# A change to a kernel

A Trainium2 kernel in raw Bass. Each change is traced through the code before it is run; then its result is given, and at the end why.

## The inputs

From the reference program:

~~~python
kernel_name = 'mk_decoder_postln_d1_seqx_r4_29e252'
~~~

The reference program's inputs, by name, type and shape:

~~~text
x: float32 [16, 256, 512]
ctx_2048: float32 [16, 256, 512]
L0_attn_Wq: float32 [512, 512]
L0_attn_bq: float32 [512]
L0_attn_Wk: float32 [512, 512]
L0_attn_bk: float32 [512]
L0_attn_Wv: float32 [512, 512]
L0_attn_bv: float32 [512]
L0_attn_Wo: float32 [512, 512]
L0_attn_bo: float32 [512]
L0_xattn_time_decay: float32 [512]
L0_xattn_time_first: float32 [512]
L0_ffn_W_gate: float32 [16, 512]
L0_ffn_W_qkv: float32 [1536, 512]
~~~

## The kernel

This version passes the check below. Parts that the changes do not touch are left out, as marked.

~~~python
import concourse.bass as bass
from concourse import mybir
from collections import namedtuple
from contextlib import ExitStack
NB, S, D = 16, 256, 512
NH, HD = 16, 32
P = 128
CC = D // P
TT = S // P
NG = 4
HG = NH // NG
VW = 2 * HD
SCALE = float(HD) ** -0.5
# ... lines 14 to 20 stand in the diff
PF_JOBS, PF_X2, PF_Q, PF_K, PF_V = 7, 0, 1, 3, 5
A_JOBS, A_M, A_OT = 8, (0, 1, 3, 5), (2, 4, 6, 7)
A_M_FIRST, A_OT_FIRST = (0, 1, 2, 4), (3, 5, 6, 7)
F_JOBS, F_KT, F_M = 5, 0, (1, 2, 3, 4)
F_LINKS, F_LINK_K3, F_LINK_PICKED = 25, 11, 15
A_LINKS, W_LINKS = 5, 1
TILES = 3 * NG
W_JOBS, W_X1J, W_YJ, W_X2J, W_GATE, W_GATE_T = 7, 0, 2, 4, 5, 6
CONSTS = 2
LAST = NB - 1
Rec = namedtuple("Rec", "max e1 e2 d key ev val y")
def build(nc, x_d, xT_d, ctxT_d, weights_d, gate_d, ch_bias_d, row_bias_d, decay_d, first_d, out_d):
    f32, f32r, bf16 = mybir.dt.float32, mybir.dt.float32r, mybir.dt.bfloat16
    ALU, ACT, AX = mybir.AluOpType, mybir.ActivationFunctionType, mybir.AxisListType
    V, A, T, G = nc.vector, nc.scalar, nc.tensor, nc.gpsimd
    ctx = ExitStack()
    with ctx:
        def sb(name, shape, dt=f32):
            return ctx.enter_context(nc.sbuf_tensor(name, shape, dt))
# ... lines 40 to 45 left out
        def sem(name):
            return ctx.enter_context(nc.semaphore(name))
# ... lines 48 to 53 left out
        HC = CC // 2
        behind = NH * S * 4 * (NG - 1) // NG
        half, longer = HC * S * 4, (HC * (S + 1) * 4 + 31) // 32 * 32
        k_stack, far_max, far_e2, far_d, far_e1, far_key, w_key, w_e1 = overlaid(
            "k_stack_region", NH * S * 4, ("k_stack", [P, NH, S], f32r, 0),
            ("far_max", [P, HC, S + 1], f32, 0), ("far_e2", [P, HC, S + 1], f32, longer),
            ("far_d", [P, HC, S], f32, 2 * longer), ("far_e1", [P, HC, S], f32, 2 * longer + half),
            ("far_key", [P, HC, S], f32, 2 * longer + 2 * half),
# ... lines 62 to 70 left out
        k_hi, far_ev, far_y = overlaid("k_hi_region", CC * S * 4, ("k_hi", [P, CC, S], f32r, 0),
                                       ("far_ev", [P, HC, S], f32, 0), ("far_y", [P, HC, S], f32, half))
# ... lines 73 to 76 left out
        xa = sb("xa", [P, TT, D])
# ... lines 78 to 135 left out
        load_w = [[sem(f"load_w{w}_{c}") for c in range(CC if w < W_O else 1)] for w in range(NW)]
        load_b, x0_hi, x0_lo, gate_split = sem("load_b"), sem("x0_hi"), sem("x0_lo"), sem("gate_split")
        load_c, load_xr, load_xa = sem("load_c"), sem("load_xr"), sem("load_xa")
        load_v = [sem(f"load_v{i}") for i in range(2)]
        load_far = [sem(f"load_far{i}") for i in range(2)]
        w_split_hi, w_split_lo, w_split_late = sem("w_split_hi"), sem("w_split_lo"), sem("w_split_late")
        consts, zero_done = sem("consts"), sem("zero_done")
        xt_hi_ready, xt_ready, xa_ready = sem("xt_hi_ready"), sem("xt_ready"), sem("xa_ready")
        a_job, a_free, f_job, f_free = sem("a_job"), sem("a_free"), sem("f_job"), sem("f_free")
        pa_job, pa_free, pf_job, pf_free = sem("pa_job"), sem("pa_free"), sem("pf_job"), sem("pf_free")
        pa_hi, pf_hi, ot_hi, x2_hi = sem("pa_hi"), sem("pf_hi"), sem("ot_hi"), sem("x2_hi")
        a_sq, a_max, f_sq, f_max = sem("a_sq"), sem("a_max"), sem("f_sq"), sem("f_max")
        a_mhi, f_mhi = sem("a_mhi"), sem("f_mhi")
        a_sk, a_exp, f_sk, f_exp = sem("a_sk"), sem("a_exp"), sem("f_sk"), sem("f_exp")
        a_pv, a_och, f_pv, f_och = sem("a_pv"), sem("a_och"), sem("f_pv"), sem("f_och")
        a_po, a_norm, f_po, f_norm = sem("a_po"), sem("a_norm"), sem("f_po"), sem("f_norm")
        a_stk = [sem(f"a_stk{g}") for g in range(NG)]
        f_stk = [sem(f"f_stk{g}") for g in range(NG)]
        a_mrow = [sem(f"a_mrow{g}") for g in range(NG)]
        f_mrow = [sem(f"f_mrow{g}") for g in range(NG)]
# ... lines 156 to 162 stand in the diff
        g_ready, g_summed = sem("g_ready"), sem("g_summed")
        stored = sem("stored")
        dve_a, dve_w, dve_f, dve_once = sem("dve_a"), sem("dve_w"), sem("dve_f"), sem("dve_once")
        pool_w, pool_once, act_once = sem("pool_w"), sem("pool_once"), sem("act_once")
        pool_ln = [sem(f"pool_ln{n}") for n in range(3)]
        ln_biased = sem("ln_biased")
        def raw(w, c):
            return w_raw[:, w, c, :]
        def first_batch(b):
            return isinstance(b, int) and b == 0
        def max_job(b, g):
            return (A_M_FIRST if first_batch(b) else A_M)[g]
        def out_job(b, g):
            return (A_OT_FIRST if first_batch(b) else A_OT)[g]
        def is_last(b):
            return isinstance(b, int) and b == LAST
        near = Rec(w_max, w_e1, w_e2, w_d, w_key, w_ev, w_val, w_y)
        far = Rec(far_max, far_e1, far_e2, far_d, far_key, far_ev, far_val, far_y)
        def is_far(b, c):
            return is_last(b) and c >= HC
        def rec(b, c):
            return far if is_far(b, c) else near
        def half_bank(b, half):
            return pp if is_last(b) and half == 1 else pw
# ... lines 187 to 196 left out
        def wait(eng, s, value):
            if not isinstance(value, int) or value > 0:
                eng.wait_ge(s, value)
        class Chain:
# ... lines 201 to 205 left out
            def wait(self):
                self.eng.wait_ge(self.s, self.base + self.n)
            def link(self, ins):
                self.mark(ins)
                self.wait()
# ... lines 211 to 216 left out
        def _(sp):
            def load_xr_of(b, stk, count):
                for g in range(NG):
                    wait(sp, stk[g], count)
# ... lines 221 to 224 left out
            def stack_max(b, g, job, s_mhi, s_free, mrow):
                wait(sp, s_mhi, NG * b + g + 1)
                for part in range(2):
                    if part:
                        wait(sp, s_free, job + 1)
# ... lines 230 to 232 left out
            def load_ctx(b, c):
                if is_far(b, c):
                    wait(sp, pa_free, PA_JOBS * (b + 1))
                elif c >= HC:
                    wait(sp, w_den, 2 * (CC * b + c - HC + 1))
                s_load = (load_far if is_far(b, c) else load_v)[c % HC]
                sp.dma_start(rec(b, c).val[:, c % HC, :], ctxT_d[b, P * c:P * (c + 1)]).then_inc(s_load, 16)
            def store(b):
                wait(sp, x3_ready, b + 1)
                sp.dma_start(out_d[b].rearrange("(c p) d -> p c d", p=P), xb[:]).then_inc(stored, 16)
            def q_stacks(b, jobs, job, s_free, groups, s_used, used, stk):
                if jobs is not None:
                    wait(sp, s_free, jobs * b + job + 2)
                for g in groups:
                    if s_used is not None:
                        wait(sp, s_used, used + 3 * (g + 1))
                    for lo, src in ((0, q_hi), (HD, q_hi), (2 * HD, q_lo)):
                        stack(q_stack, lo, src, g, stk[g])
            def k_stacks(b, groups):
                if groups[0] == 0:
                    wait(sp, pa_hi, 4 * b + PA_K + 2)
                if groups[0] == NG - 1:
                    wait(sp, w_ones, b + 1)
                for g in groups:
                    stack(k_stack, 0, k_hi, g, a_stk[g])
                    stack(k_stack, 2 * HD, k_hi, g, a_stk[g])
                    if g == 0:
                        wait(sp, pa_free, PA_JOBS * b + PA_K + 2)
# ... lines 261 to 264 left out
            def load_x(b):
                wait(sp, x2_ready, b)
                sp.dma_start(xa[:], x_d[b].rearrange("(c p) d -> p c d", p=P)).then_inc(load_xa, 16)
# ... lines 268 to 271 left out
            def iteration(t, last=False):
# ... lines 273 to 285 left out
                wait(sp, dve_f, F_LINKS * b + F_LINK_PICKED)
# ... lines 287 to 349 left out
        def _(pe):
            def products(out, lhs, rhs, middle=None, at=CC // 2, each=None):
                for c in range(CC):
                    if each is not None:
                        each(c)
                    if middle is not None and c == at:
# ... lines 356 to 365 left out
            def channels_out(bank, w, pair, middle=None, each=None):
                for i in range(2):
                    if middle is not None and i == 1:
# ... lines 369 to 376 left out
            def scores_sq(b, g, tiles, stk, per, key, s_sq, s_max):
                if tiles[0] == 0:
                    pe.wait_ge(stk[g], per * (b + 1))
                for i in tiles:
# ... lines 381 to 384 left out
                    if i == 0:
                        for k in range(HG):
                            h = HG * g + k
                            T.matmul(out[:, P * k:P * (k + 1)], q_stack[0:3 * HD, h, 0:P], key(h, 0, P, 3 * HD),
                                     start=(k == 0), stop=False, skip_group_check=True)
                        mm = mask(out[:].rearrange("p (h k) -> p h k", h=HG), mask_qk, HG)
                    else:
                        for k in range(2):
                            h = HG * g + 2 * (i - 1) + k
                            T.matmul(out[:, S * k:S * (k + 1)], q_stack[0:3 * HD, h, P:S], key(h, 0, S, 3 * HD),
# ... lines 395 to 397 left out
            def max_transpose(s_max, count, s_before, before, s_job):
                pe.wait_ge(s_max, count)
                wait(pe, s_before, before)
                T.transpose(pt[0:HG * TT, 0:P], neg_max[:].rearrange("p h c -> p (h c)"),
                            ident[:]).then_inc(s_job, 1)
            def scores_sk(b, g, tiles, mrow, key, s_sk, s_exp, shared):
# ... lines 404 to 406 left out
                for i in tiles:
# ... lines 408 to 411 left out
                    if shared:
                        h = HG * g + (2 * i if i < 2 else 0)
                        heads, lo, q = (2, 0, slice(0, S)) if i < 2 else (HG, P, slice(P, S))
                        T.matmul(out[:].rearrange("p (h q) -> p h q", h=heads), key(h, lo, P, rows),
                                 q_stack[0:rows, h:h + heads, q], start=True, stop=False, skip_group_check=True)
                    elif i < 2:
                        for k in range(2):
                            h = HG * g + 2 * i + k
                            T.matmul(out[:, S * k:S * (k + 1)], key(h, 0, P, rows), q_stack[0:rows, h, :],
                                     start=(k == 0), stop=False, skip_group_check=True)
                    else:
                        for k in range(HG):
                            h = HG * g + k
                            T.matmul(out[:, P * k:P * (k + 1)], key(h, P, P, rows), q_stack[0:rows, h, P:S],
# ... lines 426 to 453 left out
            def out_transpose(b, g):
                pe.wait_ge(a_norm, NG * b + g + 1)
                wait(pe, a_free, A_JOBS * b + out_job(b, g))
# ... lines 457 to 459 left out
            def turn_half(bank, src, half):
                for i in range(HC):
                    for c in range(TT):
                        ch = P * (HC * half + i)
                        mm = T.transpose(bank[:, S * i + P * c:S * i + P * (c + 1)], src[:, c, ch:ch + P], ident[:])
                return mm
            def x1_transpose(b, half):
                pe.wait_ge(x1_ready, b + 1)
                if half_bank(b, half) is pw:
                    wait(pe, w_free, W_JOBS * b + W_X1J + half)
                turn_half(half_bank(b, half), xa, half).then_inc(w_job, 1)
            def x2_transpose(b):
                pe.wait_ge(x2_ready, b + 1)
                pe.wait_ge(w_free, W_JOBS * b + W_X2J)
                turn_half(pw, x2_of(b), 0).then_inc(w_job, 1)
                pe.wait_ge(pa_free, values_done(b + 1))
                turn_half(pp, x2_of(b), 1).then_inc(pf_job, 1)
            def y_transpose(b, half):
                pe.wait_ge(w_yr, CC * b + HC * (half + 1))
                pe.wait_ge(w_free, W_JOBS * b + (W_YJ if half_bank(b, half) is pp else W_YJ + half))
                src, bank = rec(b, HC * half).y, half_bank(b, half)
                for c in range(TT):
                    for i in range(HC):
                        at = HC * P * c + P * i
                        mm = T.transpose(bank[:, at:at + P], src[:, i, P * c:P * (c + 1)], ident[:])
                mm.then_inc(w_job, 1)
# ... lines 486 to 492 left out
            def project_a(b, job, middle=None):
# ... lines 494 to 511 left out
                else:
                    if job == PA_Q:
                        pe.wait_ge(xt_ready, b + 1)
                    if job == PA_WO:
                        wait(pe, pf_free, PF_JOBS * b)
# ... lines 517 to 519 left out
                    elif job != PA_WO:
                        wait(pe, pa_free, PA_JOBS * b + job)
# ... lines 522 to 531 left out
            def project_f(b, job, middle=None):
                if job == PF_Q:
                    pe.wait_ge(w_free, W_JOBS * b + W_X2J + 1)
                weight_split(b, W_FQ if job < PF_K else W_FK if job < PF_V else W_FV)
                bank = bank_f(b, job)
                if bank is po and job == PF_Q + 1:
# ... lines 538 to 546 left out
            def key_transpose(b, s_before, before):
                pe.wait_ge(dve_f, F_LINKS * b + F_LINK_K3)
                wait(pe, s_before, before)
# ... lines 550 to 553 left out
            def gate_logits(b):
                pe.wait_ge(w_free, W_JOBS * b + W_GATE)
                products(pw[0:NH, 0:S], lambda c: (gate_hi[:, c, :], gate_lo[:, c, :]), tokens(0, S)).then_inc(w_job, 1)
            def gate_transpose(b):
                pe.wait_ge(w_free, W_JOBS * b + W_GATE_T)
                for c in range(TT):
                    mm = T.transpose(pw[:, P * c:P * (c + 1)], logit_t[:, P * c:P * (c + 1)], ident[:])
                mm.then_inc(w_job, 1)
# ... lines 562 to 569 left out
            def max_a(b, g, s_before=None, before=0):
                if s_before is None:
                    s_before, before = a_free, A_JOBS * b + max_job(b, g)
                max_transpose(a_max, TILES * b + 3 * (g + 1), s_before, before, a_job)
            def max_f(b, g, s_before=None, before=0):
                if s_before is None:
# ... lines 576 to 585 left out
            def iteration(t, last=False):
# ... lines 587 to 592 left out
                y_transpose(b, 1)
                pe.wait_ge(pa_free, values_done(t))
                wait(pe, f_norm, NG * b)
                wait(pe, a_norm, NG * t)
# ... lines 597 to 626 left out
                wait(pe, a_max, TILES * a_done)
# ... lines 628 to 632 left out
                wait(pe, a_exp, TILES * a_done)
# ... lines 634 to 636 left out
                wait(pe, f_free, F_JOBS * b + F_M[0] + 1)
                out_transpose(t, 3)
                sq_f(b, 1, 2)
                wait(pe, a_norm, NG * a_done)
# ... lines 641 to 653 left out
                x1_transpose(t, 0)
# ... lines 655 to 663 left out
                x1_transpose(t, 1)
# ... lines 665 to 671 left out
                wait(pe, f_max, TILES * t)
                wait(pe, a_max, TILES * (t + 1))
                sq_a(t + 1, 0, 0, 1, 2)
                turn_f(b, 3)
                def between():
                    y_transpose(t, 0)
# ... lines 678 to 685 left out
            def opening():
# ... lines 687 to 692 left out
                pe.wait_ge(w_ones, 1)
# ... lines 694 to 708 left out
                    values_a(0, g)
                turn_a(0, NG - 1)
                out_transpose(0, NG - 1)
                project_a(0, PA_WO)
                project_a(0, PA_WO + 1)
                project_a(1, PA_Q)
                x1_transpose(0, 0)
                project_a(1, PA_Q + 1)
                x1_transpose(0, 1)
                project_a(1, PA_K)
                project_a(1, PA_K + 1)
                project_a(1, PA_V)
                pe.wait_ge(a_max, TILES)
                sq_a(1, 0, 0, 1, 2)
                max_a(1, 0)
                pe.wait_ge(a_exp, TILES)
                sk_a(1, 0, 0, 1)
                y_transpose(0, 0)
# ... lines 727 to 737 stand in the diff
                sq_f(b, 3, 2)
                max_f(b, 3)
                values_f(b, 2)
# ... lines 741 to 750 stand in the diff
                gate_logits(b)
                project_f(b, PF_Q + 1)
                gate_transpose(b)
                project_f(b, PF_K)
                project_f(b, PF_K + 1)
                project_f(b, PF_V)
                key_transpose(b, a_free, A_JOBS * NB)
                pe.wait_ge(f_free, F_JOBS * b + F_KT + 1)
                sq_f(b, 0, 0, 1, 2)
                project_f(b, PF_V + 1)
                max_f(b, 0)
                sq_f(b, 1, 0, 1, 2)
                for g in range(NG):
                    sk_f(b, g, 0, 1)
                    if g:
                        turn_f(b, g - 1)
                    if g + 1 < NG:
                        max_f(b, g + 1)
# ... lines 769 to 784 left out
        def _(act):
            def split_hi(w, *chunks):
                for c in chunks or range(CC):
                    act.wait_ge(load_w[w][c if w < W_O else 0], 16)
                    A.activation(w_hi[:, w, c, :], raw(w, c), ACT.Copy).then_inc(w_split_hi, 1)
            def exps(b, g, tiles, s_sk, s_exp):
                for i in tiles:
# ... lines 792 to 797 left out
                    A.activation(dst, sk[n % 2][:], ACT.Exp, scale=SCALE).then_inc(s_exp, 1)
# ... lines 799 to 802 left out
            def value_copy(b, g, s_pv, s_och):
                act.wait_ge(s_pv, NG * b + g + 1)
                A.activation(o_ch[:].rearrange("p h q -> p (h q)"), po[:], ACT.Copy).then_inc(s_och, 1)
# ... lines 806 to 809 left out
            def out_hi(b, g):
# ... lines 811 to 814 left out
                A.activation(k_hi[:, g, :], pt[:, 0:S], ACT.Identity, bias=ch_bias[:, 2, g:g + 1])\
                    .then_inc(ot_hi, 1)
            def row_hi(job, s_job, s_read, read, s_mhi):
                act.wait_ge(s_job, job + 1)
                wait(act, s_read, read)
                A.activation(max_rows[:, 0, :], pt[0:HG * TT, 0:P], ACT.Copy).then_inc(s_mhi, 1)
# ... lines 821 to 824 left out
            def row_hi_f(b, g, s_read=None, read=0):
                if g:
                    s_read, read = f_mrow[g - 1], 32 * (b + 1)
                row_hi(F_JOBS * b + F_M[g], f_job, s_read, read, f_mhi)
            def carry_exps(b, c):
                i = c % HC
                if i == 0:
                    act.wait_ge(w_even, HC * b + c // HC + 1)
                else:
                    act.wait_ge(w_free, W_JOBS * b + W_X1J + c // HC + 1)
                w = rec(b, c)
                A.activation(w.e2[:, i, 1:S + 1], w.d[:, i, :], ACT.Relu, scale=-1.0)
                A.activation(w.e1[:, i, :], w.d[:, i, :], ACT.Relu)
                A.activation(w.d[:, i, :], w.d[:, i, :], ACT.Relu, scale=-1.0, bias=now_cap[:, c:c + 1])\
                    .then_inc(w_relu, 1)
                act.wait_ge(w_relu, CC * b + c + 1)
                A.activation(w.e2[:, i, 1:S + 1], w.e2[:, i, 1:S + 1], ACT.Exp, scale=-1.0).then_inc(w_first, 1)
                A.activation(w.e1[:, i, :], w.e1[:, i, :], ACT.Exp, scale=-1.0).then_inc(w_carry, 1)
# ... lines 843 to 848 stand in the diff
                wait(act, pa_job, PA_JOBS * (b - 1) + PA_WO)
                A.activation(xt_hi[:], x_raw[:], ACT.Copy).then_inc(xt_hi_ready, 1)
            def qk_hi(b, job):
                which, n = (0, job - PA_Q) if job < PA_K else (1, job - PA_K)
                dst = (q_hi, k_hi)[which]
                act.wait_ge(pa_job, PA_JOBS * b + job + 1)
                for i in range(2):
                    c = 2 * n + i
                    e = A.activation(dst[:, c, :], bank_of(b, job)[:, S * i:S * (i + 1)], ACT.Identity,
                                     bias=ch_bias[:, which, c:c + 1])
                e.then_inc(pa_hi, 1)
            def value_out(b, c):
                act.wait_ge(pa_job, PA_JOBS * b + PA_V + c + 1)
                if first_batch(b) and c == 0:
                    act.wait_ge(pa_free, PA_V)
                bank = bank_of(b, PA_V + c)
                A.activation(v_a[:, c, :, 0:HD], bank[:].rearrange("p (h d) -> p h d", h=NH), ACT.Copy)\
                    .then_inc(pa_free, 1)
            def fq_hi(b, n):
                act.wait_ge(pf_job, PF_JOBS * b + PF_Q + n + 1)
                A.activation(q_hi[:, 2 * n:2 * n + 2, :].rearrange("p c t -> p (c t)"), bank_f(b, PF_Q + n)[:], ACT.Copy)\
                    .then_inc(pf_hi, 1)
            def gate_sums(b):
                act.wait_ge(g_ready, b + 1)
                for c in range(TT):
                    e = A.activation(g_exp[:, c, :], logit[:, c, :], ACT.Exp, bias=g_nmax[:, c:c + 1],
                                     accum_out=g_sum[:, c:c + 1])
                e.then_inc(g_summed, 1)
            def third_norm(b):
                act.wait_ge(ln_biased, b + 1)
                x = x2_of(b)
                for c in range(TT):
                    e = A.activation(x[:, c, :], x[:, c, :], ACT.Identity, scale=rstd[:, 2, c:c + 1],
# ... lines 882 to 888 left out
            def iteration(t, last=False):
# ... lines 890 to 916 left out
                exps_f(b, 0, 2)
                if not last:
                    x_split_hi(t + 1)
                out_hi(t, 3)
                copy_f(b, 0)
                row_hi_f(b, 1)
                exps_f(b, 1, 0, 1)
                exps_f(b, 1, 2)
                if last:
                    return
                qk_hi(t + 1, PA_Q)
                copy_f(b, 1)
                row_hi_f(b, 2)
                qk_hi(t + 1, PA_Q + 1)
                carry_exps(t, 0)
                exps_f(b, 2, 0, 1)
                carry_exps(t, 1)
                now_exps(t, 0)
# ... lines 935 to 944 stand in the diff
                copy_f(b, 3)
                carry_exps(t, 3)
# ... lines 947 to 953 stand in the diff
                    act.wait_ge(s_job, count)
                    A.activation(xt_hi[:, HC * half:HC * (half + 1), :].rearrange("p c t -> p (c t)"), bank[:],
                                 ACT.Copy).then_inc(x2_hi, 1)
            def load_weight(w):
                act.dma_start(w_raw[:, w, :, :], weights_d[w].rearrange("c p d -> p c d")).then_inc(load_w[w][0], 16)
            def opening():
                act.wait_ge(load_xr, 16)
                for c in range(CC):
                    A.activation(xt_hi[:, c, :], x_raw[:, c, :], ACT.Copy)\
                        .then_inc(x0_hi if c < CC - 1 else xt_hi_ready, 1)
                split_hi(W_Q)
                act.wait_ge(load_c, 16 * 4)
                split_hi(W_K, 0, 1)
                qk_hi(0, PA_Q)
                split_hi(W_K, 2, 3)
                qk_hi(0, PA_Q + 1)
                split_hi(W_V, 0, 1)
                qk_hi(0, PA_K)
                split_hi(W_V, 2, 3)
                qk_hi(0, PA_K + 1)
                A.activation(gate_hi[:], gate, ACT.Copy).then_inc(gate_split, 1)
                A.activation(decay[:], decay[:], ACT.Exp).then_inc(act_once, 1)
                act.wait_ge(act_once, 1)
                A.activation(decay[:], decay[:], ACT.Copy, scale=-1.0).then_inc(act_once, 1)
# ... lines 978 to 995 left out
                exps_a(0, 2, 2)
                out_hi(0, 1)
                split_hi(W_O, 2, 3)
                copy_a(0, 2)
                load_weight(W_FV)
                exps_a(0, 3, 0, 1)
                exps_a(0, 3, 2)
                out_hi(0, 2)
                copy_a(0, 3)
                x_split_hi(1)
                out_hi(0, 3)
                split_hi(W_FQ)
                split_hi(W_FK)
                qk_hi(1, PA_Q)
                act.wait_ge(dve_once, 3)
                carry_exps(0, 0)
                qk_hi(1, PA_Q + 1)
                carry_exps(0, 1)
# ... lines 1014 to 1027 stand in the diff
                row_hi_f(b, 2)
                copy_f(b, 1)
                carry_exps(LAST, 0)
                carry_exps(LAST, 1)
                now_exps(LAST, 0)
                exps_f(b, 2, 0, 1)
# ... lines 1034 to 1045 stand in the diff
                third_norm(b)
                act.wait_ge(x3_ready, b + 1)
                act.dma_start(out_d[b].rearrange("(c p) d -> p c d", p=P), xb[:]).then_inc(stored, 16)
                b = LAST
                fq_hi(b, 0)
                fq_hi(b, 1)
                gate_sums(b)
                row_hi_f(b, 0, f_mrow[NG - 1], 32 * b)
                exps_f(b, 0, 0, 1)
                row_hi_f(b, 1)
                exps_f(b, 0, 2)
                copy_f(b, 0)
                exps_f(b, 1, 0, 1)
                row_hi_f(b, 2)
                exps_f(b, 1, 2)
                copy_f(b, 1)
                exps_f(b, 2, 0, 1)
                row_hi_f(b, 3)
                exps_f(b, 2, 2)
# ... lines 1065 to 1076 left out
        def _(dve):
            def split_lo(w, *chunks):
                for c in chunks or range(CC):
                    dve.wait_ge(w_split_hi, CC * w + c + 1)
                    V.tensor_tensor(w_lo[:, w, c, :], raw(w, c), w_hi[:, w, c, :].bitcast(f32),
                                    ALU.subtract).then_inc(w_split_lo, 1)
# ... lines 1083 to 1092 left out
            def rows(b, g, s_mhi, s_free):
                dve.wait_ge(s_mhi, NG * b + g + 1)
                V.tensor_tensor(max_rows[:, 1, :], pt[0:HG * TT, 0:P], max_rows[:, 0, :].bitcast(f32),
                                ALU.subtract).then_inc(s_free, 1)
# ... lines 1097 to 1102 left out
            def rows_f(b, g):
                rows(b, g, f_mhi, f_free)
            def normalise(ch, b, g, s_po, s_norm):
                dve.wait_ge(s_po, NG * b + g + 1)
                o = po[:].rearrange("p (n d) -> p n d", d=VW)
                ch.link(V.reciprocal(o_rec[:], o[:, :, HD]))
                last_op = V.tensor_tensor(o_tok[:].rearrange("p c (h d) -> p (c h) d", h=HG), o[:, :, 0:HD],
                                          o_rec[:].unsqueeze(2).to_broadcast([P, TT * HG, HD]), ALU.mult)
# ... lines 1111 to 1119 left out
            def ln_apply(n, b, src, dst, ready):
                dve.wait_ge(ln_rstd[n], b + 1)
                for c in range(TT):
                    i = V.tensor_scalar(dst[:, c, :], src[:, c, :], meanvar[:, n, c, 0:1], rstd[:, n, c:c + 1],
                                        ALU.subtract, ALU.mult)
                i.then_inc(ready, 1)
            def recurrence_start(b, c):
                i, w = c % HC, rec(b, c)
                k = half_bank(b, c // HC)[:, S * i:S * (i + 1)]
                dve.wait_ge(w_job, W_JOBS * b + W_X1J + c // HC + 1)
                if c >= HC and not is_far(b, c):
                    dve.wait_ge(w_den, 2 * (CC * b + c - HC + 1))
                V.tensor_tensor_scan(w.max[:, i, 1:S + 1], decay[:, c:c + 1].to_broadcast([P, S]), k,
                                     START_MAX, ALU.add, ALU.max).then_inc(w_pp, 1)
                V.memset(w.d[:, i, 0:1], -START_MAX)
                dve.wait_ge(w_pp, CC * b + c + 1)
                delta = V.scalar_tensor_tensor(w.d[:, i, 1:S], k[:, 1:S], decay[:, c:c + 1], w.max[:, i, 1:S],
                                               ALU.subtract, ALU.subtract)
                delta.then_inc(w_free if i == HC - 1 else w_even, 1)
            def sums(b, c):
                i, w = c % HC, rec(b, c)
                dve.wait_ge(w_carry, CC * b + c + 1)
                dve.wait_ge(w_evr, CC * b + c + 1)
                V.tensor_tensor_scan(w.e2[:, i, 1:S + 1], w.e1[:, i, :], w.e2[:, i, 1:S + 1], 0.0,
                                     ALU.mult, ALU.add)
# ... lines 1145 to 1158 stand in the diff
            def second_norm(b):
                if not is_last(b):
                    wait(dve, stored, 16 * b)
                ln_apply(1, b, xa, x2_of(b), x2_ready)
            def x2_split_lo(b, half):
                dve.wait_ge(x2_hi, 2 * b + half + 1)
                part = slice(HC * half, HC * (half + 1))
                bank, s_free = ((pw, w_free), (pp, pf_free))[half]
                V.tensor_tensor(xt_lo[:, part, :].rearrange("p c t -> p (c t)"), bank[:],
                                xt_hi[:, part, :].rearrange("p c t -> p (c t)").bitcast(f32), ALU.subtract)\
                    .then_inc(s_free, 1)
            def qk_lo(b, job):
                which, n = (0, job - PA_Q) if job < PA_K else (1, job - PA_K)
                hi, lo = (q_hi, k_hi)[which], (q_lo, k_lo)[which]
                dve.wait_ge(pa_hi, 4 * b + job + 1)
                for i in range(2):
                    c = 2 * n + i
                    o = V.scalar_tensor_tensor(lo[:, c, :], bank_of(b, job)[:, S * i:S * (i + 1)], ch_bias[:, which, c:c + 1],
                                               hi[:, c, :].bitcast(f32), ALU.add, ALU.subtract)
                o.then_inc(pa_free, 1)
            def fq_lo(b, n):
                dve.wait_ge(pf_hi, 2 * b + n + 1)
                V.tensor_tensor(q_lo[:, 2 * n:2 * n + 2, :].rearrange("p c t -> p (c t)"), bank_f(b, PF_Q + n)[:],
                                q_hi[:, 2 * n:2 * n + 2, :].rearrange("p c t -> p (c t)").bitcast(f32),
                                ALU.subtract).then_inc(pf_free, 1)
            def out_lo(b, g):
                dve.wait_ge(ot_hi, NG * b + g + 1)
                V.scalar_tensor_tensor(k_lo[:, g, :], pt[:, 0:S], ch_bias[:, 2, g:g + 1],
                                       k_hi[:, g, :].bitcast(f32), ALU.add, ALU.subtract).then_inc(a_free, 1)
# ... lines 1188 to 1191 left out
            def first_residual(b, c):
# ... lines 1193 to 1195 left out
                V.tensor_tensor(xa[:, c, :], pp[:], xa[:, c, :], ALU.add).then_inc(pa_free, 1)
            def first_stats(ch, b):
                dve.wait_ge(pa_free, PA_JOBS * (b + 1))
                ln_stats(ch, 0, xa)
            def gate_out(b):
                dve.wait_ge(w_job, W_JOBS * b + W_GATE + 1)
                V.tensor_copy(logit_t[0:NH, :], pw[0:NH, 0:S]).then_inc(w_free, 1)
            def gating(ch, b):
                dve.wait_ge(w_job, W_JOBS * b + W_GATE_T + 1)
                V.tensor_copy(logit[:], pw[:, 0:TT * P].rearrange("p (c h) -> p c h", c=TT)[:, :, 0:NH]).then_inc(w_free, 1)
                dve.wait_ge(w_free, W_JOBS * (b + 1))
                ch.mark(V.tensor_reduce(g_max, logit[:], AX.X, ALU.max))
                V.tensor_reduce(g_nmax, logit[:], AX.X, ALU.max, negate=True).then_inc(g_ready, 1)
                ch.wait()
                ch.link(V.tensor_tensor(g_eq[:], logit[:], g_max.unsqueeze(2).to_broadcast([P, TT, NH]),
                                        ALU.is_equal))
                ch.link(V.tensor_tensor(g_rank[:], g_eq[:], rank[:].unsqueeze(1).to_broadcast([P, TT, NH]),
                                        ALU.mult))
# ... lines 1214 to 1216 left out
            def gate_value(ch, b):
                assert ch.n == F_LINK_K3
                dve.wait_ge(g_summed, b + 1)
                ch.link(V.reciprocal(g_val[:], g_sum[:]))
            def pick(ch, b, job, c, dst):
                dve.wait_ge(pf_job, PF_JOBS * b + job + c + 1)
                V.tensor_tensor(picked, bank_f(b, job + c)[:].rearrange("p (h d) -> p h d", h=NH),
                                g_ind[:, c, :].unsqueeze(2).to_broadcast([P, NH, HD]), ALU.mult).then_inc(pf_free, 1)
                dve.wait_ge(pf_free, PF_JOBS * b + job + c + 1)
                ch.link(V.tensor_reduce(dst[:, c, :], picked.rearrange("p h d -> p d h"), AX.X, ALU.add))
            def pick_key(ch, b, c):
                pick(ch, b, PF_K, c, k_sel)
                ch.link(V.tensor_copy(k3[:, c, 0:3:2, :], k_sel[:, c, :].unsqueeze(1).to_broadcast([P, 2, HD])))
                ch.link(V.tensor_tensor(k3[:, c, 1, :], k_sel[:, c, :], k3[:, c, 0, :].bitcast(f32), ALU.subtract))
            def pick_value(ch, b, c):
                pick(ch, b, PF_V, c, v_sel)
                ch.link(V.tensor_scalar(v_f[:, c, 0:HD], v_sel[:, c, :], g_val[:, c:c + 1], None, ALU.mult))
            def third_residual(ch, b, g):
                normalise(ch, b, g, f_po, f_norm)
                dve.wait_ge(f_norm, NG * b + g + 1)
                cols = slice(P * g, P * (g + 1))
                x = x2_of(b)[:, :, cols]
                ch.link(V.tensor_tensor(x, x, o_tok[:], ALU.add))
            def iteration(t, last=False):
                b = t - 1
                cha = Chain(dve, dve_a, A_LINKS, t)
                chf, chy = Chain(dve, dve_f, F_LINKS, b), Chain(dve, dve_w, W_LINKS, b)
# ... lines 1244 to 1250 left out
                second_norm(b)
# ... lines 1252 to 1262 left out
                gating(chf, b)
# ... lines 1264 to 1266 left out
                pick_key(chf, b, 0)
                normalise_a(cha, t, 2)
                pick_key(chf, b, 1)
# ... lines 1270 to 1272 left out
                assert chf.n == F_LINK_K3
                maxima_f(b, 0)
                gate_value(chf, b)
                pick_value(chf, b, 0)
                rows_f(b, 0)
                normalise_a(cha, t, 3)
                pick_value(chf, b, 1)
                assert chf.n == F_LINK_PICKED + 1
                maxima_f(b, 1)
                out_lo(t, 3)
                rows_f(b, 1)
                first_residual(t, 0)
                third_residual(chf, b, 0)
# ... lines 1286 to 1289 left out
                ln_apply(0, t, xa, xa, x1_ready)
                maxima_f(b, 2, 2)
                if last:
                    return chf
                qk_lo(t + 1, PA_Q)
                recurrence_start(t, 0)
                rows_f(b, 2)
                recurrence_start(t, 1)
                third_residual(chf, b, 1)
# ... lines 1299 to 1304 left out
                rows_f(b, 3)
# ... lines 1306 to 1308 left out
                third_residual(chf, b, 2)
# ... lines 1310 to 1317 left out
                third_residual(chf, b, 3)
                ln_stats(chf, 2, xb)
                chf.close()
# ... lines 1321 to 1330 left out
            V.memset(now_high[:], NOW_HIGH)
            V.memset(minus_one, -1.0)
            V.memset(minus_half, -0.5).then_inc(consts, 1)
            def opening():
                cha = Chain(dve, dve_a, A_LINKS, 0)
                for c in range(CC):
# ... lines 1337 to 1340 left out
                    V.tensor_tensor(xt_lo[:, c, :], x_raw[:, c, :], xt_hi[:, c, :].bitcast(f32), ALU.subtract)\
# ... lines 1342 to 1353 left out
                V.tensor_tensor(gate_lo[:], gate, gate_hi[:].bitcast(f32), ALU.subtract)
                dve.wait_ge(act_once, 2)
                V.tensor_tensor(now_cap[:], first[:], decay[:], ALU.add).then_inc(dve_once, 1)
                dve.wait_ge(dve_once, 2)
                V.tensor_scalar(now_cap[:], now_cap[:], -1.0, NOW_HIGH, ALU.mult, ALU.add).then_inc(dve_once, 1)
# ... lines 1359 to 1382 left out
                ln_apply(0, 0, xa, xa, x1_ready)
# ... lines 1384 to 1386 left out
                qk_lo(1, PA_Q + 1)
                sums(0, 0)
                sums(0, 1)
                recurrence_start(0, 2)
                qk_lo(1, PA_K)
                divide(0, 0)
                qk_lo(1, PA_K + 1)
                divide(0, 1)
                recurrence_start(0, 3)
                sums(0, 2)
                maxima_a(1, 0, 0, 1)
                maxima_a(1, 0, 2)
                rows_a(1, 0)
                sums(0, 3)
                divide(0, 2)
                second_residual(0, 0)
            def ending(chf):
                b = LAST - 1
# ... lines 1405 to 1412 stand in the diff
                sums(LAST, 0)
                sums(LAST, 1)
                maxima_f(b, 3, 0, 1)
                divide(LAST, 0)
                sums(LAST, 2)
                maxima_f(b, 3, 2)
                rows_f(b, 3)
                divide(LAST, 1)
                sums(LAST, 3)
                third_residual(chf, b, 2)
# ... lines 1423 to 1436 stand in the diff
                fq_lo(b, 0)
                gate_out(b)
                fq_lo(b, 1)
                gating(chf, b)
                pick_key(chf, b, 0)
                pick_key(chf, b, 1)
                dve.wait_ge(f_job, F_JOBS * b + F_KT + 1)
                V.tensor_copy(kf_stack[0:3 * HD, :], pt[0:3 * HD, 0:S]).then_inc(f_free, 1)
                maxima_f(b, 0)
                gate_value(chf, b)
                pick_value(chf, b, 0)
                rows_f(b, 0)
                maxima_f(b, 1)
                pick_value(chf, b, 1)
                rows_f(b, 1)
                maxima_f(b, 2)
                third_residual(chf, b, 0)
                rows_f(b, 2)
                maxima_f(b, 3)
                third_residual(chf, b, 1)
                rows_f(b, 3)
                third_residual(chf, b, 2)
                third_residual(chf, b, 3)
                ln_stats(chf, 2, x_last)
                chf.close()
# ... lines 1462 to 1467 left out
        def _(pool):
            def inverse_std(b, n):
                pool.wait_ge(ln_stat[n], b + 1)
                G.tensor_tensor(var_eps[:, n, :], meanvar[:, n, :, 1], eps[:], ALU.add).then_inc(pool_ln[n], 1)
                pool.wait_ge(pool_ln[n], 2 * b + 1 if n == 2 else b + 1)
                G.tensor_tensor(rstd[:, n, :], var_eps[:, n, :], minus_half, ALU.pow).then_inc(ln_rstd[n], 1)
            def third_bias(b):
                G.tensor_tensor(neg_mean, meanvar[:, 2, :, 0], minus_one, ALU.mult).then_inc(pool_ln[2], 1)
                pool.wait_ge(pool_ln[2], 2 * (b + 1))
                pool.wait_ge(ln_rstd[2], b + 1)
                G.tensor_tensor(ln_bias, neg_mean, rstd[:, 2, :], ALU.mult).then_inc(ln_biased, 1)
            def add_bo(b):
                pool.wait_ge(load_xa, 16 * (b + 1))
                for c in range(TT):
                    i = G.tensor_tensor(xa[:, c, :], xa[:, c, :], bo_row[:], ALU.add)
                i.then_inc(xa_ready, 1)
            def x_split_lo(b):
                pool.wait_ge(xt_hi_ready, b + 1)
                G.tensor_tensor(xt_lo[:], x_raw[:], xt_hi[:].bitcast(f32), ALU.subtract).then_inc(xt_ready, 1)
            now, after = slice(1, S + 1), slice(0, S)
            def weighted(b, c):
                i, w = c % HC, rec(b, c)
                if c >= HC and not is_far(b, c):
                    pool.wait_ge(w_yr, CC * b + c - HC + 1)
                pool.wait_ge(w_first, CC * b + c + 1)
                if is_far(b, c):
                    pool.wait_ge(load_far[i], 16)
                else:
                    pool.wait_ge(load_v[i], 16 * (HC * b + c // HC + 1))
                G.tensor_tensor(w.ev[:, i, :], w.e2[:, i, now], w.val[:, i, :], ALU.mult).then_inc(w_evr, 1)
            def products(b, c):
                i, w = c % HC, rec(b, c)
                ch = Chain(pool, pool_w, CC, b)
                ch.n = c
                pool.wait_ge(w_scan, CC * b + c + 1)
                pool.wait_ge(w_now, CC * b + c + 1)
                G.tensor_tensor(w.key[:, i, :], w.e2[:, i, after], w.d[:, i, :], ALU.add).then_inc(w_den, 1)
                ch.mark(G.tensor_tensor(w.ev[:, i, :], w.d[:, i, :], w.val[:, i, :], ALU.mult))
                ch.wait()
                G.tensor_tensor(w.ev[:, i, :], w.max[:, i, after], w.ev[:, i, :], ALU.add).then_inc(w_den, 1)
# ... lines 1508 to 1517 stand in the diff
                G.memset(k_stack[3 * HD:3 * HD + 2, NH - HG:, :].bitcast(f32), 1.0).then_inc(w_ones, 1)
                pool.wait_ge(w_ones, b + 2)
            G.memset(ident[:], 0.0).then_inc(zero_done, 1)
            G.memset(mask_qk[:], 0.0).then_inc(zero_done, 1)
            G.memset(mask_kq[:], 0.0).then_inc(zero_done, 1)
            G.iota(rank[:], pattern=[[-1, NH]], base=NH, channel_multiplier=0,
                   allow_small_or_imprecise_dtypes=True).then_inc(zero_done, 1)
            pool.wait_ge(zero_done, 4)
            G.affine_select(out=ident[:], in_=ident[:], compare_op=ALU.not_equal, fill=1.0, base=0,
                            pattern=[[-1, P]], channel_multiplier=1).then_inc(pool_once, 1)
            G.affine_select(out=mask_qk[:], in_=mask_qk[:], compare_op=ALU.is_ge, fill=MASKED, base=0,
                            pattern=[[-1, P]], channel_multiplier=1).then_inc(pool_once, 1)
            G.affine_select(out=mask_kq[:], in_=mask_kq[:], compare_op=ALU.is_ge, fill=MASKED, base=0,
                            pattern=[[1, P]], channel_multiplier=-1).then_inc(pool_once, 1)
            pool.wait_ge(pool_once, 3)
            G.tensor_copy(ident_b[:], ident[:]).then_inc(consts, 1)
            pool.wait_ge(consts, CONSTS)
            G.memset(k_stack[3 * HD:3 * HD + 2, :, :].bitcast(f32), 1.0).then_inc(w_ones, 1)
            pool.wait_ge(w_ones, 1)
            def split_lo(w):
                for c in range(CC):
                    pool.wait_ge(w_split_hi, CC * w + c + 1)
                    G.tensor_tensor(w_lo[:, w, c, :], raw(w, c), w_hi[:, w, c, :].bitcast(f32),
                                    ALU.subtract).then_inc(w_split_late, 1)
# ... lines 1542 to 1630 left out
~~~

## The check

Each version is built for the chip and then run in the instruction-level simulator with its race detector on. The run must end, and the outputs must be finite and agree with the reference within bounds. A version can fail by a data race, a semaphore race, a deadlock, NaN or inf, wrong values, a read of memory that it has not written, or a refusal by the build. The simulator fills memory that was never written with NaN and refuses most reads of bytes that still belong to an earlier tile.

## Change 1, to the kernel above

~~~diff
--- before.py
+++ after.py
@@ -14,7 +14,7 @@
 EPS = 1e-5
 MASKED = -1e30
 START_MAX = -1e38
-NOW_HIGH = 60.0
+NOW_HIGH = 40.0
 W_Q, W_K, W_V, W_O, W_FQ, W_FK, W_FV = range(7)
 NW = 7
 PA_JOBS, PA_Q, PA_K, PA_V, PA_WO = 8, 0, 2, 4, 6
@@ -156,7 +156,7 @@
         w_job, w_free = sem("w_job"), sem("w_free")
         w_pp, w_even, w_relu = sem("w_pp"), sem("w_even"), sem("w_relu")
         w_carry, w_first, w_now, w_evr, w_scan = sem("w_carry"), sem("w_first"), sem("w_now"), sem("w_evr"), sem("w_scan")
-        w_den, w_rec, w_yr, w_ones = sem("w_den"), sem("w_rec"), sem("w_yr"), sem("w_ones")
+        w_den, w_rec, w_yr, w_ones, w_log, w_inv, w_raw_y = sem("w_den"), sem("w_rec"), sem("w_yr"), sem("w_ones"), sem("w_log"), sem("w_inv"), sem("w_raw_y")
         ln_stat = [sem(f"ln_stat{n}") for n in range(3)]
         ln_rstd = [sem(f"ln_rstd{n}") for n in range(3)]
         x1_ready, x2_ready, x3_ready = sem("x1_ready"), sem("x2_ready"), sem("x3_ready")
@@ -727,11 +727,11 @@
             def ending():
                 b = LAST - 1
                 sq_f(b, 2, 2)
+                x1_transpose(LAST, 0)
                 max_f(b, 2)
+                x1_transpose(LAST, 1)
                 values_f(b, 1)
                 turn_f(b, 1)
-                x1_transpose(LAST, 0)
-                x1_transpose(LAST, 1)
                 sk_f(b, 2, 0, 1)
                 sq_f(b, 3, 0, 1)
                 sk_f(b, 2, 2)
@@ -741,10 +741,10 @@
                 turn_f(b, 2)
                 sk_f(b, 3, 0, 1)
                 sk_f(b, 3, 2)
+                y_transpose(LAST, 0)
                 values_f(b, 3)
+                y_transpose(LAST, 1)
                 turn_f(b, 3)
-                y_transpose(LAST, 0)
-                y_transpose(LAST, 1)
                 b = LAST
                 x2_transpose(b)
                 project_f(b, PF_Q)
@@ -843,6 +843,13 @@
             def now_exps(b, c):
                 d = rec(b, c).d[:, c % HC, :]
                 A.activation(d, d, ACT.Exp, scale=-1.0, bias=now_high[:, 0:1]).then_inc(w_now, 1)
+            def inverse(b, c):
+                w, i = rec(b, c), c % HC
+                act.wait_ge(w_scan, CC * b + c + 1)
+                act.wait_ge(w_den, 2 * (CC * b + c) + 1)
+                A.activation(w.e1[:, i, :], w.key[:, i, :], ACT.Ln).then_inc(w_log, 1)
+                act.wait_ge(w_log, CC * b + c + 1)
+                A.activation(w.e1[:, i, :], w.e1[:, i, :], ACT.Exp, scale=-1.0).then_inc(w_inv, 1)
             def x_split_hi(b):
                 act.wait_ge(load_xr, 16 * (b + 1))
                 wait(act, pf_job, PF_JOBS * (b - 1))
@@ -935,10 +942,12 @@
                 exps_f(b, 2, 2)
                 now_exps(t, 1)
                 qk_hi(t + 1, PA_K)
+                inverse(t, 0)
                 copy_f(b, 2)
                 row_hi_f(b, 3)
                 qk_hi(t + 1, PA_K + 1)
                 exps_f(b, 3, 0, 1)
+                inverse(t, 1)
                 exps_f(b, 3, 2)
                 carry_exps(t, 2)
                 now_exps(t, 2)
@@ -947,7 +956,9 @@
                 now_exps(t, 3)
                 row_hi_a(t + 1, 0, f_mrow[NG - 1], 32 * t)
                 value_out(t + 1, 0)
+                inverse(t, 2)
                 exps_a(t + 1, 0, 0, 1)
+                inverse(t, 3)
             def x2_split_hi(b):
                 for half, s_job, count, bank in ((0, w_job, W_JOBS * b + W_X2J + 1, pw),
                                                  (1, pf_job, PF_JOBS * b + PF_X2 + 1, pp)):
@@ -1014,14 +1025,18 @@
                 now_exps(0, 0)
                 now_exps(0, 1)
                 qk_hi(1, PA_K)
+                inverse(0, 0)
+                inverse(0, 1)
                 carry_exps(0, 2)
                 now_exps(0, 2)
                 qk_hi(1, PA_K + 1)
                 carry_exps(0, 3)
                 now_exps(0, 3)
                 value_out(1, 0)
+                inverse(0, 2)
                 row_hi_a(1, 0, a_mrow[NG - 1], 32)
                 exps_a(1, 0, 0, 1)
+                inverse(0, 3)
                 split_hi(W_FV)
             def ending():
                 b = LAST - 1
@@ -1034,12 +1049,16 @@
                 carry_exps(LAST, 2)
                 now_exps(LAST, 1)
                 exps_f(b, 2, 2)
+                inverse(LAST, 0)
                 carry_exps(LAST, 3)
                 now_exps(LAST, 2)
+                inverse(LAST, 1)
                 row_hi_f(b, 3)
                 copy_f(b, 2)
                 now_exps(LAST, 3)
+                inverse(LAST, 2)
                 exps_f(b, 3, 0, 1)
+                inverse(LAST, 3)
                 exps_f(b, 3, 2)
                 copy_f(b, 3)
                 x2_split_hi(LAST)
@@ -1145,14 +1164,19 @@
                 V.tensor_tensor_scan(w.max[:, i, 1:S + 1], w.e1[:, i, :], w.ev[:, i, :], 0.0,
                                      ALU.mult, ALU.add).then_inc(w_scan, 1)
             def divide(b, c):
-                dve.wait_ge(w_den, 2 * (CC * b + c) + 1)
-                key = rec(b, c).key[:, c % HC, :]
-                V.reciprocal(key, key).then_inc(w_rec, 1)
+                w, i = rec(b, c), c % HC
+                dve.wait_ge(w_inv, CC * b + c + 1)
+                V.tensor_tensor(w.key[:, i, :], w.key[:, i, :], w.e1[:, i, :], ALU.mult).then_inc(w_rec, 1)
+                dve.wait_ge(w_rec, CC * b + c + 1)
+                dve.wait_ge(w_raw_y, CC * b + c + 1)
+                wait(dve, w_job, W_JOBS * b + W_YJ + 1 if c >= HC and w is near else W_JOBS * (b - 1) + W_YJ + 2)
+                V.scalar_tensor_tensor(w.y[:, i, :], w.key[:, i, :], 2.0, w.ev[:, i, :], ALU.subtract, ALU.mult)\
+                    .then_inc(w_yr, 1)
             def second_residual(b, half):
                 dve.wait_ge(w_job, W_JOBS * b + W_YJ + half + 1)
                 cols = slice(HC * P * half, HC * P * (half + 1))
-                V.tensor_tensor(xa[:, :, cols], half_bank(b, half)[:].rearrange("p (c d) -> p c d", c=TT), xa[:, :, cols],
-                                ALU.add).then_inc(w_free, 1)
+                V.tensor_tensor(xa[:, :, cols], xa[:, :, cols], half_bank(b, half)[:].rearrange("p (c d) -> p c d", c=TT),
+                                ALU.subtract).then_inc(w_free, 1)
             def second_stats(ch, b):
                 dve.wait_ge(w_free, W_JOBS * b + W_YJ + 2)
                 ln_stats(ch, 1, xa)
@@ -1405,8 +1429,8 @@
                 V.memset(far.max[:, :, 0:1], 0.0)
                 V.memset(far.e2[:, :, 0:1], 0.0)
                 recurrence_start(LAST, 0)
+                rows_f(b, 2)
                 recurrence_start(LAST, 1)
-                rows_f(b, 2)
                 recurrence_start(LAST, 2)
                 recurrence_start(LAST, 3)
                 third_residual(chf, b, 1)
@@ -1423,14 +1447,14 @@
                 divide(LAST, 2)
                 divide(LAST, 3)
                 second_residual(LAST, 0)
-                third_residual(chf, b, 3)
                 second_residual(LAST, 1)
                 chy = Chain(dve, dve_w, W_LINKS, LAST)
                 second_stats(chy, LAST)
                 chy.close()
+                third_residual(chf, b, 3)
+                second_norm(LAST)
                 ln_stats(chf, 2, xb)
                 chf.close()
-                second_norm(LAST)
                 b, chf = LAST, Chain(dve, dve_f, F_LINKS, LAST)
                 x2_split_lo(b, 0)
                 x2_split_lo(b, 1)
@@ -1508,10 +1532,9 @@
             def quotient(b, c):
                 i = c % HC
                 pool.wait_ge(w_den, 2 * (CC * b + c + 1))
-                pool.wait_ge(w_rec, CC * b + c + 1)
+                pool.wait_ge(w_inv, CC * b + c + 1)
                 w = rec(b, c)
-                wait(pool, w_job, W_JOBS * b + W_YJ + 1 if c >= HC and w is near else W_JOBS * (b - 1) + W_YJ + 2)
-                G.tensor_tensor(w.y[:, i, :], w.ev[:, i, :], w.key[:, i, :], ALU.mult).then_inc(w_yr, 1)
+                G.tensor_tensor(w.ev[:, i, :], w.ev[:, i, :], w.e1[:, i, :], ALU.mult).then_inc(w_raw_y, 1)
             def ones_back(b):
                 pool.wait_ge(w_yr, CC * (b + 1))
                 G.tensor_tensor(spare_pool[0:1, :], eps[0:1, 0:1], eps[0:1, 0:1], ALU.add)
~~~

### Trace

1. Hunks in order.
- `NOW_HIGH` goes from 60 to 40 (it feeds `now_high` and `now_cap`).
- New semaphores `w_log`, `w_inv`, `w_raw_y`.
- PE ending: `x1_transpose(LAST, ·)` and `y_transpose(LAST, ·)` move earlier (banks `pw`, `pp`).
- ACT: new `inverse(b, c)` overwrites `w.e1[:, i, :]` with Ln of `w.key`, then Exp.
- Calls to `inverse` in ACT iteration, opening and ending.
- DVE `divide` now reads `key` and `e1`, writes `key`, then writes `w.y` and increments `w_yr`.
- `second_residual` becomes `xa` minus the bank.
- DVE ending: `rows_f(b, 2)`, `third_residual(chf, b, 3)` and `second_norm(LAST)` move.
- Pool `quotient` multiplies `w.ev` by `w.e1` in place and increments `w_raw_y`.

2. Arithmetic. With r = exp(-ln key), the final op gives (key·r − 2)·(ev·r), which is the negative of one Newton-corrected quotient. `second_residual` computes `xa` − bank, so the sign returns to plus. At token 0, `d` is 1e38, the ACT Relu of `-d + now_cap` gives 0, and the exponential is exp(40), about 2.4e17. Column 0 of `e2` is the zero state, so key is finite and positive there. Later columns carry a max-normalised sum. Ln receives no zero. The formula holds.

3. Operand legality. `w.key`, `w.ev`, `w.e1` and `w.y` are handled as SBUF records; Pool touches no PSUM in `quotient`. `second_residual` has one PSUM input on DVE, which the Trainium skill's PSUM page allows (at most one tensor input from PSUM). Nothing is refused here.

4. `inverse` against the scans. It waits `w_scan >= CC*b + c + 1`, and that increment sits on the second scan of `sums`, which reads `w.e1`; the first scan is earlier on the in-order DVE. It also waits `w_den >= 2*(CC*b+c)+1`, satisfied by the key add of `products`. For b=0, c=0 the values are 1 and 1. The Exp is separated from the Ln by `w_log`. So the write of `e1` is ordered after its old readers, and the read of `key` after its writer.

5. `divide` and `quotient` for c=0. DVE waits `w_inv >= 1`, multiplies `key` by `e1`, then waits `w_rec >= 1` and `w_raw_y >= 1`. Pool waits `w_den >= 2` and `w_inv >= 1`, reads `e1`, and increments `w_raw_y`. Neither waits for the other in a cycle. These reads of `e1` by DVE and Pool are new: the old `divide` read only `key`, and the old `quotient` read `ev` and `key`.

6. Question: who overwrites `e1[:, 0, :]` next, and does that write follow the new readers? Every access uses `i = c % HC` with HC = 2, and for b=0 `rec(0, c)` is `near` for all four c. So c=0 and c=2 share the same bytes of `w_e1`, index 0. The next writer is `carry_exps(0, 2)`: `A.activation(w.e1[:, i, :], w.d[:, i, :], ACT.Relu)`.
Its only wait before that write is `act.wait_ge(w_even, HC * b + c // HC + 1)`, which is `w_even >= 2`.

7. Who supplies `w_even` = 2. `recurrence_start` puts its increment on `w_even` when `i` is 0, so c=0 gives 1 and c=2 gives 2. The printed DVE opening runs `sums(0, 0)`, `sums(0, 1)`, `recurrence_start(0, 2)`, `qk_lo(1, PA_K)`, `divide(0, 0)`. The second increment therefore comes before `divide(0, 0)` has even been issued. `recurrence_start(0, 2)` itself waits `w_den >= 2`, which is `products(0, 0)`, and neither `w_inv` nor `w_yr`.

8. Question: does another wait on ACT order the write after the read? The ACT opening runs `qk_hi(1, PA_K)`, `inverse(0, 0)`, `inverse(0, 1)`, `carry_exps(0, 2)`. `inverse(0, 1)` waits `w_scan >= 2` (from `sums(0, 1)`, before `divide(0, 0)` on DVE), `w_den >= 3` (the first op of `products(0, 1)` on Pool) and its own `w_log`. `products(0, 1)` waits `w_scan >= 2` and `w_now >= 2`. None of these is produced by `divide(0, 0)`.
The Pool opening is left out. If `quotient(0, 0)` stands before `products(0, 1)` there, the Pool read could be ordered through `w_den`; but `quotient(0, 0)` waits `w_inv`, not any `divide` semaphore, so the DVE read gains nothing from it. A `weighted(0, 2)` ahead of `products(0, 1)` would wait for `w_first` 3, from the later `carry_exps(0, 2)`, so that is not a workable order.

9. The consequence. After `inverse(0, 0)` finishes, `divide(0, 0)` may read `e1[:, 0, :]` on DVE while ACT writes the Relu of the new `d` into the same bytes. The only ACT work between is `inverse(0, 1)`. The Trainium skill's overview says engines run in parallel and meet only through semaphores; no semaphore joins this read to this write. An unlucky timing would give a wrong key·r factor as well.
Before the change this order was sound, because the last reader of `e1[0]` was the scan in `sums(0, 0)`, which precedes `recurrence_start(0, 2)` on DVE.

10. Index 1 for comparison. `carry_exps(0, 3)` waits `w_free >= W_X1J + 1 + 1` = 2, whose second increment comes from `recurrence_start(0, 3)`. That follows `divide(0, 1)` in the DVE opening, and `divide(0, 1)` waits `w_raw_y`, so both readers precede it. The contrast confirms that index 0 is the exposed one in the opening.

11. End of `e1`'s life. `ones_back` waits `w_yr >= CC*(b+1)`, and `w_yr` now comes from the last op of `divide`, after both reads. That reuse of the `k_stack` tail is covered.

12. The `w_yr` move. `y_transpose` waits `w_yr >= CC*b + HC*(half+1)`, still satisfied only by finished `y` writes. The wait on `w_job` for overwriting `w.y` travelled from `quotient` to `divide` with the same counts.

13. Ending order. PE puts `y_transpose(LAST, 0)` after `sk_f(b, 3, 2)` and `y_transpose(LAST, 1)` after `values_f(b, 3)`. DVE reaches `divide(LAST, 3)` past `third_residual(chf, b, 2)`, whose `turn_f(b, 2)` is earlier on PE. `third_residual(chf, b, 3)` now follows the second norm's statistics, and it needs `turn_f(b, 3)`, which PE issues after both transposes. `rows_f(b, 2)` after `recurrence_start(LAST, 0)` needs `x1_transpose(LAST, 0)`, which PE issues before `max_f(b, 2)`. No cycle shows in the printed lines.

14. Weighing. The arithmetic, the end-of-batch reuse and the reordered ending hold in the printed lines. What fails is the reuse of `e1` index 0 between c=0 and c=2 in the opening: DVE's read in `divide(0, 0)` and ACT's write in `carry_exps(0, 2)` have no ordering, on any schedule. It occurs in batch 0, ahead of any output comparison. The forecast is a data race.

Verdict before the run: it fails with a data race (chance of passing: 6 in 100).

### Result

The version failed with a data race.

~~~text
RaceCondition: Single-core race (core 0)
WRITE(w_e1_58) without proper synchronization with prior op READ(w_e1_58) which is Pool instruction #36, but this WRITE is only synchronized with Pool instructions through #33.
Prior Instruction I-6052 :  PL TensorTensor wait:S[w_inv]>=1 out=[dt.float32@w_ev_set:[[512, 128], [1, 256]]] in=[dt.float32@w_ev_set:[[512, 128], [1, 256]], dt.float32@w_e1_58_set:[[512, 128], [1, 256]]] op=AluOpType.mult  update:S[w_raw_y]++1
Current Instruction I-3749 : ACT Activation out=[dt.float32@w_e1_58_set:[[512, 128], [1, 256]]] in=[dt.float32@w_d_set:[[512, 128], [1, 256]], 0, 1, 0] func=ActivationFunctionType.Relu 
~~~

## Trying a fix

Steps 6 to 9 found this fault. The message's WRITE is the first `e1` Relu of `carry_exps(0, 2)` on ACT; Pool instruction #36, waiting `w_inv >= 1`, is `quotient(0, 0)`, the second unprotected reader. A repair that keeps the inverse in `e1` must order both readers first; `w_yr` does.

~~~diff
--- before.py
+++ after.py
@@ -835,4 +835,6 @@
                 w = rec(b, c)
                 A.activation(w.e2[:, i, 1:S + 1], w.d[:, i, :], ACT.Relu, scale=-1.0)
+                if c >= HC and not is_far(b, c):
+                    act.wait_ge(w_yr, CC * b + c - HC + 1)
                 A.activation(w.e1[:, i, :], w.d[:, i, :], ACT.Relu)
                 A.activation(w.d[:, i, :], w.d[:, i, :], ACT.Relu, scale=-1.0, bias=now_cap[:, c:c + 1])\
~~~

`w_yr` at that count follows the `divide` of chunk c - HC, which read `e1` and waited for `w_raw_y`, so both reads precede the Relu at c = 2 and 3 in every batch. The new risk is a deadlock. `weighted` already needs the same `w_yr` count, and the opening has `divide(0, 0)` before anything from `carry_exps(0, 2)`. The left-out DVE and Pool iteration order likely agrees. A second hidden fault weighs more. Chance of passing: 82 in 100.

The patched version passed the check.

The pass confirms that the added `w_yr` wait closes the race without a deadlock in the simulator; the patched version was not run on a chip. It cures the fault and keeps the whole change, but ACT also waits for the last op of `divide`, which no longer reads `e1`. The wait at c = 3 was not tested alone. "in every batch" is false: `is_far` skips the wait in batch `LAST`, where c = 2 and 3 use `far_e1`. The iteration order was a guess at left-out lines.

## Why change 1 failed

A buffer may be rewritten only after its last reader on each engine, and here the change added readers without moving the signal that frees the buffer. The rule comes from the Trainium skill's architecture overview: engines run in parallel and meet only through semaphores. Before the change the scans of `sums` were the last readers, and DVE order put them ahead of the `w_even` increment. On a chip a `quotient` or `divide` could likewise read a Relu value as the inverse (not run).

The trace in hindsight. Steps 6 to 8 decided it, and they hold: `w_even >= 2` waits for no reader of the new inverse, and `w_den >= 3` adds nothing for them.

The trace built its verdict on the DVE read in `divide(0, 0)`; the message names the Pool read of the same bytes. Step 8 left that Pool read open because the Pool opening is left out, and the result settles it: the read is unordered. The message does not name the DVE read, but no printed wait ordered it either; the patched version orders both. Step 2's "Ln receives no zero" rested partly on left-out lines. Step 9's "The only ACT work between is `inverse(0, 1)`" is false: the `e2` Relu of `carry_exps(0, 2)` also stands before the `e1` Relu, but it waits for no reader either.

To carry over. When a change parks a new result in a buffer whose old last reader gave the release signal, find the next writer of the same index and check that its wait follows every new reader on each engine.
